# Patch embedding, linear attention and top-two routed experts over eight batches

A Trainium2 kernel in raw Bass, and a series of changes to it. Each change is traced through the code, then its result is given.

The kernel runs as a software pipeline of steps from -2 to 8, with steps 2 to 5 in a `Fori` loop. Step `i` builds tokens for batch `i + 2`, normalises and projects keys and values for batch `i + 1`, does attention, second norm and routing for batch `i`, and runs the experts for batch `i - 1`. Each engine has its own instruction order, and counting semaphores with per-batch targets order the engines against each other. The eight PSUM banks are reused by many products, so many waits exist only to show that a bank has been read. The last steps drop the finished stages, start the last batch's experts already in step 7, and use other banks through `drain` and `last_step`.

## The inputs

The reference program's inputs, by name, type and shape:

~~~text
x: float32 [8, 64, 128, 64]
L0_tok_W: float32 [64, 1152]
L0_attn_w_qkv: float32 [64, 1536]
L0_attn_w_out: float32 [512, 64]
L0_attn_b_out: float32 [64]
L0_ffn_router_w1: float32 [64, 32]
L0_ffn_router_b1: float32 [32]
L0_ffn_router_w2: float32 [32, 6]
L0_ffn_router_b2: float32 [6]
L0_ffn_expert_w1: float32 [6, 64, 64]
L0_ffn_expert_b1: float32 [6, 64]
L0_ffn_expert_w2: float32 [6, 64, 64]
L0_ffn_expert_b2: float32 [6, 64]
L0_ffn_expert_w3: float32 [6, 64, 64]
L0_ffn_expert_b3: float32 [6, 64]
~~~

## The kernel

This version passes the check below. Parts that the changes do not touch are left out, as marked.

~~~python
from contextlib import ExitStack
import numpy as np
import concourse.bass as bass
from concourse import mybir
F32 = mybir.dt.float32
F32R = mybir.dt.float32r
ALU = mybir.AluOpType
ACT = mybir.ActivationFunctionType
AX = mybir.AxisListType
B, C, T, V = 8, 64, 128, 64
PATCH, STRIDE = 16, 8
NP = (T + STRIDE - PATCH) // STRIDE + 1
FREQ = PATCH // 2 + 1
D = 64
TOK = V * NP
P = 128
NT = TOK // P
CH = 512
NK = CH // P
H = 8
E = 6
PAIRS = E // 2
UNITS = PAIRS * 2
RH = 32
EPS = 1e-5
CG = 4
FOLD_K = CG * 2 * FREQ
WROWS = 32
FOLD_PARTS = (("fold", PATCH * CG), ("wfold", C // CG * D))
FIRST_PARTS = (("ident", P), ("wkv", 2 * H * D))
HEADS_PARTS = (("wqT", 4 * D), ("wo", 4 * D))
REST_PARTS = (("w1", E * D), ("w2", PAIRS * P), ("w3", PAIRS * D), ("rw1", P), ("b_out", D),
              ("b1", PAIRS), ("b2", PAIRS), ("rb1", 1), ("rw2", E), ("rb2", E),
              ("b3", D), ("sel", PAIRS * P), ("lower", E * E), ("halves", 2))
def width(parts):
    return sum(w for _, w in parts)
# ... lines 37 to 43 left out
    def __init__(self, register, scale, offset):
        self.register, self.scale, self.offset = register, scale, offset
    def __add__(self, n):
        return Count(self.register, self.scale, self.offset + n)
    def __sub__(self, n):
        return self + -n
    def __mul__(self, n):
        return Count(self.register, self.scale * n, self.offset * n)
    __rmul__ = __mul__
def value(n):
    return n.register * n.scale + n.offset if isinstance(n, Count) else n
def drain(i):
    return not isinstance(i, Count) and i >= B - 1
def last_step(i):
    return not isinstance(i, Count) and i == B
# ... lines 59 to 82 left out
def build(nc, x, fold_in, first_in, heads_in, rest_in, out):
    with ExitStack() as ctx:
        def sb(name, shape, dt=F32):
            return ctx.enter_context(nc.sbuf_tensor(name, shape, dt))
        def sem(name):
            return ctx.enter_context(nc.semaphore(name))
        bank = [ctx.enter_context(nc.psum_tensor(f"bank{n}", [P, CH], F32)) for n in range(8)]
# ... lines 90 to 96 left out
        def z2_ps(u, i):
            return bank[0] if drain(i) and u % 2 else bank[5]
# ... lines 99 to 102 left out
        def outturn_ps(i):
            return bank[3] if last_step(i) else bank[2] if drain(i) else bank[6]
# ... lines 105 to 189 left out
        taps_dram = nc.dram_tensor("taps_dram", [PATCH, C, D], F32, kind="Internal").ap()
# ... lines 191 to 250 left out
        LN_VAR = NT + 5
        LN_NORMED = NT + 9
        LN_STEPS = LN_NORMED + 2
        ROUTE_STEPS = 20
        def wait(eng, s, count):
            if isinstance(count, Count) or count > 0:
                eng.wait_ge(s, value(count))
        def steps(eng, step):
            step(-2, True, False, False, False)
            step(-1, True, True, False, False)
            step(0, True, True, True, False)
            step(1, True, True, True, True)
            with eng.Fori(0, B - 4) as n:
                step(Count(n, 1, 2), True, True, True, True)
            step(B - 2, False, True, True, True)
            step(B - 1, False, False, True, True)
            step(B, False, False, False, True)
        def patches_of(b):
            return xt_first if not isinstance(b, Count) and b == 0 else xt
        def group(tile):
            return (tile % NK) * 2 + tile // NK
        block = ctx.enter_context(nc.Block())
        @block.sync
        def _(sp):
# ... lines 275 to 300 left out
            load_x(1)
            def step(i, do_t, do_a, do_b, do_c, more=True):
                if do_t and do_a and more:
                    sp.wait_ge(tok_done, value(i + 3))
# ... lines 305 to 323 left out
        def _(pe):
# ... lines 325 to 354 left out
            def tokens(b, part):
                if part == 0:
                    pe.wait_ge(x_loaded, value(64 * b + 64))
                for n in (2 * part, 2 * part + 1):
                    half, s = n // 4, n % 4
                    for c in range(2):
                        last = pe.matmul(tok_ps[64 * c:64 * c + 64, :], tap[:, half, s, :],
                                         patches_of(b)[:, 8 * c + half:8 * c + half + 8, s, :],
                                         start=(n == 0), stop=(n == 7))
                if part == 3:
                    last.then_inc(tok_done, 1)
            def scaled_products(b):
                pe.wait_ge(moment_copied, value(b + 1))
                pe.wait_ge(squared, value(2 * NT * b + 2 * NT))
                for h in range(H):
                    last = pe.matmul(u_ps[64 * (h % 2):64 * (h % 2) + 64, (h // 2) * D:(h // 2 + 1) * D],
                                     moment[:, h * D:(h + 1) * D], vo[:, h % 2, h // 2, :],
                                     start=True, stop=True)
                last.then_inc(u_done, 1)
            def gate_matrix(b):
                pe.wait_ge(u_copied, value(b + 1))
                for q in range(4):
                    last = pe.matmul(g_ps[:, 0:D], qkT[:, q].rearrange("p c i -> p (c i)"),
                                     u_sb[:, q, :], start=(q == 0), stop=(q == 3))
                last.then_inc(g_done, 1)
            def attention(b):
                pe.wait_ge(g_split, value(2 * b + 2))
                for n in range(NT):
                    for g in (g_h, g_l):
                        last = pe.matmul(y_ps[:, group(n) * D:(group(n) + 1) * D],
                                         xnT[:, n * P:(n + 1) * P], g[:, :],
                                         start=(g is g_h), stop=(g is g_l))
                last.then_inc(y_done, 1)
            def step(i, do_t, do_a, do_b, do_c):
                t, a, b, c = i + 2, i + 1, i, i - 1
                def turn_h():
                    pe.wait_ge(hT_ready, value(a + 1))
                    wait(pe, squared, 2 * NT * a)
                    for k in range(NK):
                        last = pe.transpose(hturn_ps[:, k * P:(k + 1) * P], hT[:, k * P:(k + 1) * P],
                                            ident_sb[:, :])
                    last.then_inc(h_turned, 1)
                def turn_weights():
                    if not isinstance(c, Count) and c in (0, B - 1):
                        pe.wait_ge(route, ROUTE_STEPS * (c + 1))
                    for k in range(NK):
                        last = pe.transpose(wturn_ps[0:2 * WROWS, k * P:(k + 1) * P],
                                            wsplit[:, 2 * k:2 * k + 2, :].bitcast(F32), ident_sb[:, :])
                    last.then_inc(w_turned, 1)
                def first(u, c=c):
                    pair, ch = u // 2, u % 2
                    if u == 0:
                        wait(pe, hid2_ready, UNITS * c)
                    elif u == 1 and drain(i) and c == b:
                        pe.wait_ge(hidw_ready, UNITS * c)
                    elif u == 1:
                        wait(pe, out_ready, c)
                    elif u == 2:
                        wait(pe, outT_ready, c)
                    else:
                        pe.wait_ge(hid1_ready, value(UNITS * c + u - 2))
                    for w in (w1_h, w1_l):
                        last = pe.matmul(f_ps[u % 3][:, :], w[:, pair * P:(pair + 1) * P],
                                         fT[:, ch * CH:(ch + 1) * CH],
                                         start=(w is w1_h), stop=(w is w1_l))
                    last.then_inc(z1_done, 1)
                def second(u, c=c):
                    if u < 2:
                        pe.wait_ge(hid1_ready, value(UNITS * c + 4))
                    if drain(i):
                        pe.wait_ge(hid2_ready, UNITS * c + max(u - 1, 0))
                    elif u > 0:
                        pe.wait_ge(hid2_ready, value(UNITS * c + u))
                    pe.matmul(z2_ps(u, i)[:, :], w2_sb[:, u // 2, :], hid1[u][:, :],
                              start=True, stop=True).then_inc(z2_done, 1)
                def spread(u):
                    pair, ch = u // 2, u % 2
                    if u == 0:
                        pe.wait_ge(hid1_ready, value(UNITS * c + 5))
                        pe.wait_ge(wT_ready, value(c + 1))
                    elif not last_step(i):
                        pe.wait_ge(hidw_ready, value(UNITS * c + (u - 1 if drain(i) else u)))
                    elif u == 3:
                        pe.wait_ge(out_ready, c)
                    elif u == 4:
                        pe.wait_ge(hid2_ready, UNITS * B)
                    r = slice(WROWS * ch, WROWS * ch + 2 * E)
                    pe.matmul(wb_ps(u, i)[:, :], sel_r[r, pair * P:(pair + 1) * P], wT[r, :],
                              start=True, stop=True).then_inc(wb_done, 1)
                def third(pair):
                    if pair == 0:
                        pe.matmul(z3_ps[:, :], b3_st[:, :], wT[:, :], start=True, stop=False)
                    pe.wait_ge(hidw_ready, value(UNITS * c + 2 * pair + 2))
                    for ch in range(2):
                        pe.matmul(z3_ps[64 * ch:64 * ch + 64, :], w3_sb[:, pair, :],
                                  hidw[(2 * pair + ch) % 4][:, :], start=False,
                                  stop=(pair == PAIRS - 1)).then_inc(z3_done, 1)
                def turn_out():
                    pe.wait_ge(outT_ready, value(c + 1))
                    if drain(i):
                        pe.wait_ge(h2_ready, B)
                    for k in range(NK):
                        last = pe.transpose(outturn_ps(i)[:, k * P:(k + 1) * P], outT[:, k * P:(k + 1) * P],
                                            ident_sb[:, :])
                    last.then_inc(out_turned, 1)
                def turn_f():
                    pe.wait_ge(lnb, value(LN_STEPS * b + LN_STEPS))
                    if do_c:
                        pe.wait_ge(wT_ready, value(c + 1))
                    else:
                        pe.wait_ge(hT_ready, b + 3)
                    for ch in range(2):
                        for k in range(NK):
                            last = pe.transpose(fturn_ps[ch][:, k * P:(k + 1) * P],
                                                f_split[:, group(ch * NK + k), :].bitcast(F32),
                                                ident_sb[:, :])
                        last.then_inc(f_turned, 1)
                def router_hidden():
                    pe.wait_ge(fT_ready, value(2 * b + 2))
# ... lines 474 to 478 left out
                def logits():
# ... lines 480 to 483 left out
                    last.then_inc(logits_done, 1)
                def turn_xn():
                    pe.wait_ge(lna, value(LN_STEPS * a + LN_STEPS))
                    if do_b:
                        pe.wait_ge(u_copied, value(b + 1))
                    for ch in range(2):
                        for k in range(NK):
                            last = pe.transpose(xturn_ps[ch][:, k * P:(k + 1) * P],
                                                xn_split[:, group(ch * NK + k), :].bitcast(F32),
                                                ident_sb[:, :])
                        last.then_inc(xn_turned, 1)
                def keys(n):
                    for half in range(2):
                        m = 2 * n + half
                        if m == 0:
                            pe.wait_ge(xnT_ready, value(2 * a + 2))
                        elif m == 2:
                            if do_b:
                                pe.wait_ge(h2_ready, value(b + 1))
                        elif m >= 3:
                            pe.wait_ge(squared, value(2 * NT * a + m - 2))
                        for w in (wkv_h, wkv_l):
                            last = pe.matmul(bank[m % 3][:, :], xnT[:, n * P:(n + 1) * P],
                                             w[:, half * H:(half + 1) * H, :],
                                             start=(w is wkv_h), stop=(w is wkv_l))
                        last.then_inc(kv_done, 1)
                def moments(n, a=a):
                    if n == 0:
                        if do_b:
                            pe.wait_ge(route, value(ROUTE_STEPS * b + 1))
                    pe.wait_ge(scaled_ready, value(NT * a + n + 2))
                    for tile in (n, n + 1):
                        r = 64 * (tile % 2)
                        pe.matmul(moment_ps[r:r + 64, :], xn[:, group(tile), :], scaled[tile % 4][:, :, :],
                                  start=(n == 0), stop=(n == NT - 2)).then_inc(moment_done, 1)
                if not do_a and do_t:
                    for part in range(4):
                        tokens(t, part)
                    return
                if not do_a and not do_b:
                    turn_weights()
                    second(4)
                    second(5)
                    for u in range(UNITS):
                        spread(u)
                    for pair in range(PAIRS):
                        third(pair)
                    turn_out()
                    return
                if do_a:
                    turn_h()
                if not do_b:
                    head_products()
                    for part in range(4):
                        tokens(t, part)
                    pe.wait_ge(prep, PREP_STEPS)
                if do_b and not do_c:
                    moments(NT - 2, b)
                    tokens(t, 0)
                    pe.wait_ge(prep_act, 4)
                    scaled_products(b)
                    tokens(t, 1)
                    gate_matrix(b)
                    tokens(t, 2)
                    attention(b)
                    turn_xn()
                    tokens(t, 3)
                    for n in range(4):
                        keys(n)
                    turn_f()
                    keys(4)
                    router_hidden()
                    keys(5)
                    logits()
                    keys(6)
                    moments(0)
                    keys(7)
                    moments(2)
                    moments(4)
                    return
                if do_c:
                    turn_weights()
                    first(0)
                    first(1)
                    moments(NT - 2, b)
                    first(2)
                    scaled_products(b)
                    first(3)
                    gate_matrix(b)
                    first(4)
                    attention(b)
                if do_c:
                    first(5)
                if drain(i):
                    for u in range(3):
                        second(u)
                        spread(u)
                    turn_f()
                    second(3)
                    spread(3)
                    router_hidden()
                    third(0)
                    second(4)
                    spread(4)
                    logits()
                    second(5)
                    spread(5)
                    third(1)
                    third(2)
                    first(0, b)
                    first(1, b)
                    turn_out()
                    for u in range(2, UNITS):
                        first(u, b)
                    for u in range(4):
                        second(u, b)
                    return
                turn_xn()
                if do_c:
                    second(0)
                    spread(0)
                keys(0)
                if do_c:
                    second(1)
                keys(1)
                if do_c:
                    spread(1)
                    second(2)
                if do_b:
                    turn_f()
                if do_c:
                    spread(2)
                keys(2)
                if do_c:
                    third(0)
                if do_b:
                    router_hidden()
                keys(3)
                if do_c:
                    second(3)
                    spread(3)
                if do_b:
                    logits()
                    pe.wait_ge(rh_ready, value(2 * b + 2))
                if do_t and do_c:
                    tokens(t, 0)
                keys(4)
                if do_c:
                    third(1)
                    second(4)
                    spread(4)
                if do_t and do_c:
                    tokens(t, 1)
                keys(5)
                moments(0)
                if do_t and do_c:
                    tokens(t, 2)
                if do_c:
                    second(5)
                    spread(5)
                keys(6)
                if do_t and do_c:
                    tokens(t, 3)
                keys(7)
                if do_c:
                    third(2)
                moments(2)
                if do_c:
                    turn_out()
                moments(4)
            steps(pe, step)
        @block.scalar
        def _(act):
            act.dma_start(first_all[:, :], first_in).then_inc(first_loaded, 16)
            act.wait_ge(taps_mul, 1)
            nc.scalar.activation(taps_sb[:, :], f_ps[0][:, :], ACT.Copy).then_inc(taps_copied, 1)
            act.wait_ge(prep_turned, 1)
            nc.scalar.activation(wkvT[:, :, :, :], f_ps[2][:, :].rearrange(
                "p (a q j) -> p a q j", a=2, q=4), ACT.Copy).then_inc(prep_act, 1)
            def copy_heads():
                act.wait_ge(prep_mul, 2)
                nc.scalar.activation(qkT[:, :, :, :], bank[4][:, 0:4 * D].rearrange(
                    "p (q i) -> p q i", q=4).unsqueeze(2).broadcast_to([P, 4, 2, D]), ACT.Copy,
                    scale=1.0 / TOK).then_inc(prep_act, 1)
                for n in range(2):
                    nc.scalar.activation(vo[:, n], bank[5 + n][:, 0:4 * D].rearrange(
                        "p (q o) -> p q o", q=4), ACT.Copy).then_inc(prep_act, 1)
            def step(i, do_t, do_a, do_b, do_c):
                t, a, b, c = i + 2, i + 1, i, i - 1
                def square(n):
                    for half in range(2):
                        m = 2 * n + half
                        act.wait_ge(kv_done, value(2 * NT * a + m + 1))
                        if half == 0:
                            wait(act, reduced, NT * a + n - 3)
                        nc.scalar.activation(squares[n % 4][:, half * H:(half + 1) * H, :],
                                             bank[m % 3][:, :].rearrange("p (h d) -> p h d", d=D),
                                             ACT.Square).then_inc(squared, 1)
                def std(n):
                    act.wait_ge(varred, value(NT * a + n + 2))
                    nc.scalar.activation(stdprod[:, n:n + 2, :], varprod[:, n:n + 2, :],
                                         ACT.Sqrt).then_inc(std_ready, 1)
                def relu1(u, c=c):
                    act.wait_ge(z1_done, value(UNITS * c + u + 1))
                    wait(act, z2_done, UNITS * (c - 1) + u + 1)
                    nc.scalar.activation(hid1[u][:, :], f_ps[u % 3][:, :], ACT.Relu,
                                         bias=b1_sb[:, u // 2:u // 2 + 1]).then_inc(hid1_ready, 1)
                def relu2(u, c=c):
                    act.wait_ge(z2_done, value(UNITS * c + u + 1))
                    wait(act, hidw_ready, UNITS * (c - 1) + u + 1)
                    nc.scalar.activation(hid2[u][:, :], z2_ps(u, i)[:, :], ACT.Relu,
                                         bias=b2_sb[:, u // 2:u // 2 + 1]).then_inc(hid2_ready, 1)
                def keep_h2():
                    wait(act, out_ready, c)
                    nc.scalar.activation(h2_keep[:, :, :], h2[:, :, :], ACT.Copy).then_inc(h2_kept, 1)
                def router_exp(count, dst, src):
                    act.wait_ge(route, value(ROUTE_STEPS * b + count))
                    nc.scalar.activation(rt[dst][:, :, :], rt[src][:, :, :], ACT.Exp).then_inc(route_exp, 1)
                def copy_f():
                    for ch in range(2):
                        act.wait_ge(f_turned, value(2 * b + ch + 1))
                        nc.scalar.activation(fT[:, ch * CH:(ch + 1) * CH], fturn_ps[ch][:, :],
                                             ACT.Copy).then_inc(fT_ready, 1)
                def router_relu():
                    for ch in range(2):
                        act.wait_ge(rh_done, value(2 * b + ch + 1))
                        wait(act, logits_done, b)
                        nc.scalar.activation(rhid[:, ch * CH:(ch + 1) * CH], rh_ps[ch][0:RH, :], ACT.Relu,
                                             bias=rb1_sb[:, 0:1]).then_inc(rh_ready, 1)
                def copy_out():
                    act.wait_ge(z3_done, value(UNITS * c + UNITS))
                    wait(act, out_turned, c)
                    nc.scalar.activation(outT[:, :], z3_ps[:, :], ACT.Copy).then_inc(outT_ready, 1)
                def copy_tokens():
                    act.wait_ge(tok_done, value(t + 1))
                    wait(act, h_turned, t)
                    nc.scalar.activation(hT[:, :].rearrange("p (k a v) -> p a k v", k=NK, a=2),
                                         tok_ps[:, :].rearrange("p (a k v) -> p a k v", k=NK, a=2),
                                         ACT.Copy).then_inc(hT_ready, 1)
                def norm_std(chain, count, st, ready):
                    act.wait_ge(chain, value(count + LN_VAR))
                    nc.scalar.activation(st["std"][:, :], st["var"][:, :], ACT.Sqrt).then_inc(ready, 1)
                if do_a:
                    act.wait_ge(h_turned, value(a + 1))
                    wait(act, bias_added, a)
                    wait(act, lna, LN_STEPS * a)
                    nc.scalar.activation(h_tok[:, :, :], hturn_ps[:, :].rearrange("p (g o) -> p g o", o=D),
                                         ACT.Copy).then_inc(h_ready, 1)
                if do_b and not do_c:
                    norm_std(lna, LN_STEPS * a, lnst["a"], lna_std)
                if do_c:
                    act.wait_ge(w_turned, value(c + 1))
                    wait(act, z3_done, UNITS * c)
                    nc.scalar.activation(wT[:, :], wturn_ps[0:2 * WROWS, :], ACT.Copy).then_inc(wT_ready, 1)
                if do_c and do_b:
                    relu1(0)
                    relu1(1)
                if do_b:
                    act.wait_ge(moment_done, value(NT * b + NT))
                    wait(act, u_done, b)
                    nc.scalar.activation(moment[:, :], moment_ps[:, :], ACT.Copy).then_inc(moment_copied, 1)
                if do_b:
                    act.wait_ge(u_done, value(b + 1))
                    wait(act, g_done, b)
                    nc.scalar.activation(u_sb[:, :, :], u_ps[:, 0:4 * D].rearrange(
                        "p (q o) -> p q o", q=4), ACT.Copy).then_inc(u_copied, 1)
                if do_a and (do_c or not do_b):
                    norm_std(lna, LN_STEPS * a, lnst["a"], lna_std)
                if do_a and not do_b:
                    copy_heads()
                if do_c and not do_b:
                    relu2(4)
                    relu2(5)
                if do_c:
                    keep_h2()
                if do_c and not do_b:
                    copy_out()
                    return
                if do_t and not do_a:
                    copy_tokens()
                    return
                if do_c:
                    for u in range(2, 6):
                        relu1(u)
                if drain(i):
                    relu2(0)
                    relu2(1)
                    norm_std(lnb, LN_STEPS * b, lnst["b"], lnb_std)
                    relu2(2)
                    copy_f()
# ... lines 774 to 779 left out
                    for u in range(3):
                        relu1(u, b)
                    router_exp(14, "exp2", "shifted2")
                    for u in range(3, UNITS):
                        relu1(u, b)
                    for u in range(4):
                        relu2(u, b)
                    return
                for ch in range(2):
                    act.wait_ge(xn_turned, value(2 * a + ch + 1))
                    nc.scalar.activation(xnT[:, ch * CH:(ch + 1) * CH], xturn_ps[ch][:, :],
                                         ACT.Copy).then_inc(xnT_ready, 1)
                if do_b and not do_c:
                    square(0)
                    norm_std(lnb, LN_STEPS * b, lnst["b"], lnb_std)
                    copy_tokens()
                    square(1)
# ... lines 797 to 809 left out
                    std(6)
                    return
                if do_c:
                    relu2(0)
                if do_b:
                    norm_std(lnb, LN_STEPS * b, lnst["b"], lnb_std)
                square(0)
                if do_c:
# ... lines 818 to 851 left out
        def _(pool):
            pool.wait_ge(rest_loaded, 16)
            def step(i, do_t, do_a, do_b, do_c):
                a = i + 1
                if do_a:
                    pool.wait_ge(h_ready, value(a + 1))
                    wait(pool, h2_ready, a)
                    nc.gpsimd.tensor_tensor(h_bias[:, :, :], h_tok[:, :, :],
                                            bout_bc[:, :].unsqueeze(1).broadcast_to([P, NT, D]),
                                            ALU.add).then_inc(bias_added, 1)
                    for n in range(NT):
                        pool.wait_ge(rstd_ready, value((NT * a + 2 * (n // 2) + 2)))
                        wait(pool, moment_done, NT * a + n - 3)
                        nc.gpsimd.tensor_tensor(
                            scaled[n % 4][:, :, :],
                            xn[:, group(n), :].unsqueeze(1).broadcast_to([P, H, D]),
                            rstd_kv[:, n, :].unsqueeze(2).broadcast_to([P, H, D]),
                            ALU.mult).then_inc(scaled_ready, 1)
            steps(pool, step)
        @block.vector
        def _(dve):
# ... lines 873 to 907 left out
            def norm_stats(src, st, chain, base):
                for g in range(NT):
                    vec.bn_stats(st["stats"][:, g, :], src[:, g, :]).then_inc(chain, 1)
                dve.wait_ge(chain, value(base + NT))
                s = st["stats"]
                vec.tensor_tensor(st["diff"][:, :], s[:, :, 1], s[:, :, 4], ALU.subtract).then_inc(chain, 1)
                vec.tensor_tensor(st["m2"][:, :], s[:, :, 2], s[:, :, 5], ALU.add).then_inc(chain, 1)
                dve.wait_ge(chain, value(base + NT + 2))
                vec.scalar_tensor_tensor(st["diff2"][:, :], st["diff"][:, :], D / 4.0, st["diff"][:, :],
                                         ALU.mult, ALU.mult).then_inc(chain, 1)
                dve.wait_ge(chain, value(base + NT + 3))
                vec.tensor_tensor(st["var"][:, :], st["m2"][:, :], st["diff2"][:, :], ALU.add).then_inc(chain, 1)
                dve.wait_ge(chain, value(base + NT + 4))
                vec.tensor_scalar(st["var"][:, :], st["var"][:, :], 1.0 / D, EPS, ALU.mult,
                                  ALU.add).then_inc(chain, 1)
                vec.scalar_tensor_tensor(st["mean"][:, :], st["diff"][:, :], -0.5, s[:, :, 1], ALU.mult,
                                         ALU.add).then_inc(chain, 1)
                dve.wait_ge(chain, value(base + NT + 6))
                vec.tensor_tensor(centred[:, :, :], src[:, :, :], bcast_d(st["mean"][:, :]),
                                  ALU.subtract).then_inc(chain, 1)
            def norm(dst, split, st, chain, base, std_sem, std_count):
                dve.wait_ge(std_sem, value(std_count))
                vec.reciprocal(st["rstd"][:, :], st["std"][:, :]).then_inc(chain, 1)
                dve.wait_ge(chain, value(base + NT + 8))
                vec.tensor_tensor(dst[:, :, :], centred[:, :, :], bcast_d(st["rstd"][:, :]),
                                  ALU.mult).then_inc(chain, 1)
                dve.wait_ge(chain, value(base + LN_NORMED))
                vec.tensor_copy(split[:, :, 0:D], dst[:, :, :]).then_inc(chain, 1)
                dve.wait_ge(chain, value(base + LN_NORMED + 1))
                vec.tensor_tensor(split[:, :, D:2 * D], dst[:, :, :], split[:, :, 0:D].bitcast(F32),
                                  ALU.subtract).then_inc(chain, 1)
            def routing(b, part):
                base = ROUTE_STEPS * b
                done = [(0, 3, 14)[part]]
                def then(ins):
                    ins.then_inc(route, 1)
                    done[0] += 1
                def settle():
                    dve.wait_ge(route, value(base + done[0]))
# ... lines 947 to 965 left out
                    other = rt["prob"][:, :, :].unsqueeze(2).broadcast_to([P, NT, E, E])
                    own = rt["prob"][:, :, :].unsqueeze(3).broadcast_to([P, NT, E, E])
                    then(vec.tensor_tensor(above[:, :, :, :], other, own, ALU.is_gt))
                    then(vec.tensor_tensor(equal[:, :, :, :], other, own, ALU.is_equal))
                    then(vec.tensor_reduce(rs["pmax"][:, :], rt["prob"][:, :, :], AX.X, ALU.max))
                    settle()
                    then(vec.tensor_tensor(before[:, :, :, :], equal[:, :, :, :], lower_bc[:, :].rearrange(
                        "p (i j) -> p i j", i=E).unsqueeze(1).broadcast_to([P, NT, E, E]), ALU.mult))
                    settle()
                    then(vec.tensor_tensor(outrank[:, :, :, :], above[:, :, :, :], before[:, :, :, :], ALU.add))
                    settle()
                    then(vec.tensor_reduce(rt["rank"][:, :, :], outrank[:, :, :, :], AX.X, ALU.add))
                    settle()
                    then(vec.tensor_scalar(rt["chosen"][:, :, :], rt["rank"][:, :, :], 1.5, None, ALU.is_lt))
                    then(vec.tensor_tensor(rt["shifted2"][:, :, :], rt["prob"][:, :, :], bcast_e(rs["pmax"][:, :]),
                                           ALU.subtract))
                else:
                    dve.wait_ge(route_exp, value(2 * b + 2))
                    wait(dve, w_turned, b)
                    then(vec.tensor_tensor(rt["kept"][:, :, :], rt["exp2"][:, :, :], rt["chosen"][:, :, :],
                                           ALU.mult))
                    settle()
                    then(vec.tensor_reduce(rs["sum2"][:, :], rt["kept"][:, :, :], AX.X, ALU.add))
                    settle()
                    then(vec.reciprocal(rs["rsum2"][:, :], rs["sum2"][:, :]))
                    settle()
                    then(vec.tensor_tensor(rt["weight"][:, :, :], rt["kept"][:, :, :], bcast_e(rs["rsum2"][:, :]),
                                           ALU.mult))
                    settle()
                    parts = wsplit[:, :, 0:4 * E].rearrange("p g (r q e) -> p g r q e", r=2, q=2)
                    twice = rt["weight"][:, :, :].unsqueeze(2).broadcast_to([P, NT, 2, E])
                    then(vec.tensor_copy(parts[:, :, :, 0, :], twice))
                    settle()
                    then(vec.tensor_tensor(parts[:, :, :, 1, :], twice, parts[:, :, :, 0, :].bitcast(F32),
                                           ALU.subtract))
                    assert done[0] == ROUTE_STEPS
            def step(i, do_t, do_a, do_b, do_c):
                a, b, c = i + 1, i, i - 1
                def reduce(n):
                    dve.wait_ge(squared, value(2 * NT * a + 2 * n + 2))
                    vec.tensor_reduce(sumsq[:, n, :], squares[n % 4][:, :, :], AX.X,
                                      ALU.add).then_inc(reduced, 1)
                def vars_of(n):
                    dve.wait_ge(reduced, value(NT * a + n + 2))
                    vec.tensor_scalar(variance[:, n:n + 2, :], sumsq[:, n:n + 2, :], 1.0 / D, EPS,
                                      ALU.mult, ALU.add).then_inc(varred, 1)
                    dve.wait_ge(varred, value(NT * a + n + 1))
                    vec.tensor_tensor(varprod[:, n:n + 2, :], variance[:, n:n + 2, 0:H],
                                      variance[:, n:n + 2, H:2 * H], ALU.mult).then_inc(varred, 1)
                def rstd(n):
                    dve.wait_ge(std_ready, value((NT // 2) * a + n // 2 + 1))
                    vec.reciprocal(rstd_kv[:, n:n + 2, :], stdprod[:, n:n + 2, :]).then_inc(rstd_ready, 2)
                def weigh(u):
                    dve.wait_ge(hid2_ready, value(UNITS * c + u + 1))
                    dve.wait_ge(wb_done, value(UNITS * c + u + 1))
                    wait(dve, z3_done, UNITS * c + u - 3)
                    vec.tensor_tensor(hidw[u % 4][:, :], hid2[u][:, :], wb_ps(u, i)[:, :],
                                      ALU.mult).then_inc(hidw_ready, 1)
                def output():
                    dve.wait_ge(out_turned, value(c + 1))
                    dve.wait_ge(h2_kept, value(c + 1))
                    wait(dve, out_stored, 32 * c)
                    vec.tensor_tensor(out_sb[:, :, :, :].rearrange("p c k o -> p k c o"),
                                      outturn_ps(i)[:, :].rearrange("p (k c o) -> p k c o", k=NK, c=2),
                                      h2_keep[:, :, :].rearrange("p (k c) o -> p k c o", c=2),
                                      ALU.add).then_inc(out_ready, 1)
                if do_a:
                    dve.wait_ge(h_ready, value(a + 1))
                    norm_stats(h_tok, lnst["a"], lna, LN_STEPS * a)
                def split_g():
                    dve.wait_ge(g_done, value(b + 1))
                    wait(dve, y_done, b)
                    vec.tensor_copy(g_h[:, :], g_ps[:, 0:D]).then_inc(g_split, 1)
                    dve.wait_ge(g_split, value(2 * b + 1))
                    vec.tensor_tensor(g_l[:, :], g_ps[:, 0:D], g_h[:, :].bitcast(F32),
                                      ALU.subtract).then_inc(g_split, 1)
                def norm_a():
                    wait(dve, moment_done, NT * a)
                    wait(dve, scaled_ready, NT * a)
                    norm(xn, xn_split, lnst["a"], lna, LN_STEPS * a, lna_std, a + 1)
                def add_attention():
                    dve.wait_ge(y_done, value(b + 1))
                    dve.wait_ge(bias_added, value(b + 1))
                    wait(dve, h2_kept, b)
                    vec.tensor_tensor(h2[:, :, :], y_ps[:, :].rearrange("p (g o) -> p g o", o=D),
                                      h_bias[:, :, :], ALU.add).then_inc(h2_ready, 1)
                    dve.wait_ge(h2_ready, value(b + 1))
                    norm_stats(h2, lnst["b"], lnb, LN_STEPS * b)
                def norm_b():
                    wait(dve, f_turned, 2 * b)
                    norm(f_tok, f_split, lnst["b"], lnb, LN_STEPS * b, lnb_std, b + 1)
                if do_b and not do_c:
                    norm_a()
                    split_g()
                    add_attention()
                    reduce(0)
                    norm_b()
                    reduce(1)
                    vars_of(0)
                    reduce(2)
                    rstd(0)
                    reduce(3)
                    vars_of(2)
                    reduce(4)
                    rstd(2)
                    reduce(5)
                    vars_of(4)
                    routing(b, 0)
                    rstd(4)
                    reduce(6)
                    routing(b, 1)
                    reduce(7)
                    vars_of(6)
                    routing(b, 2)
                    rstd(6)
                    return
                if do_b:
                    split_g()
                if do_a:
                    norm_a()
                if do_b:
                    add_attention()
                if do_c:
                    weigh(0)
                if do_b:
                    norm_b()
                if do_c:
                    weigh(1)
                if not do_a:
                    if do_c:
                        weigh(2)
                        weigh(3)
                    if do_b:
                        routing(b, 0)
                    if do_c:
                        weigh(4)
                        weigh(5)
                    if do_b:
                        routing(b, 1)
                    if do_c:
                        output()
                    if do_b:
                        routing(b, 2)
                    return
                reduce(0)
                if do_c:
                    weigh(2)
                reduce(1)
                vars_of(0)
                reduce(2)
                rstd(0)
                reduce(3)
                vars_of(2)
                if do_c:
                    weigh(3)
                rstd(2)
                if do_b:
                    routing(b, 0)
                reduce(4)
                if do_b:
                    routing(b, 1)
                if do_c:
                    weigh(4)
                reduce(5)
                vars_of(4)
                if do_b:
                    routing(b, 2)
                if do_c:
                    weigh(5)
                reduce(6)
                rstd(4)
                reduce(7)
                vars_of(6)
                rstd(6)
                if do_c:
                    output()
            steps(dve, step)
PREP_STEPS = 17
def kernel(**inputs):
# ... lines 1145 to 1187 left out
    for name, array in laid.items():
        array = np.ascontiguousarray(array)
        arrays[f"in_{name}"] = array
        args.append(nc.dram_tensor(f"in_{name}", array.shape, F32, kind="ExternalInput").ap())
    out = nc.dram_tensor("out", (B, TOK, D), F32, kind="ExternalOutput").ap()
# ... lines 1193 to 1196 left out
~~~

## The check

Each version is built for the chip and then run in the instruction-level simulator with its race detector on. The run must end, and the outputs must be finite and agree with the reference within bounds. A version can fail by a data race (a PSUM bank conflict among them), a semaphore race, a deadlock, NaN or inf, wrong values, a read of memory that it has not written, or a refusal by the build. The simulator fills memory that was never written with NaN and refuses most reads of bytes that still belong to an earlier tile.

## Change 1, to the kernel above

~~~diff
--- before.py
+++ after.py
@@ -981,7 +981,6 @@
                                            ALU.subtract))
                 else:
                     dve.wait_ge(route_exp, value(2 * b + 2))
-                    wait(dve, w_turned, b)
                     then(vec.tensor_tensor(rt["kept"][:, :, :], rt["exp2"][:, :, :], rt["chosen"][:, :, :],
                                            ALU.mult))
                     settle()
~~~

The change removes the vector engine's wait on `w_turned` at the start of the last part of `routing`. Two things are to be checked: whether the `wb_done` waits in `weigh` already order the previous batch's `turn_weights` reads before the new writes to `wsplit`, and whether that ordering holds in every step that runs `routing(b, 2)`, the first and the draining ones included.

Take step 3, where `b` is 3 and `c` is 2. `turn_weights` reads `wsplit` in four transposes, and the last raises `w_turned` to 3. The scalar engine's copy into `wT` waits for that 3 and raises `wT_ready` to 3. `spread(0)` waits for this and raises `wb_done` from 12 to 13. `weigh(0)` waits for 13 on the vector queue, ahead of the `parts` writes of `routing(b, 2)`. The Trainium skill's TensorE page has matmuls complete in program order and counts a transpose as one, so all four reads are over by then.

In step 0 `routing(b, 2)` has no `weigh` before it. There the old `wait` emitted nothing for a count of 0, and `do_c` has been false so far, so no `turn_weights` precedes it. Steps 1 to 6 issue `weigh(0)` to `weigh(4)` before `routing(b, 2)`; step 7 issues all six. Step 8 routes nothing. Each `weigh(0)` already implies the removed count.

Verdict: it passes the check.

Result: the version passed the check.

## Change 2, to the kernel above

~~~diff
--- before.py
+++ after.py
@@ -605,14 +605,13 @@
                 keys(0)
                 if do_c:
                     second(1)
+                    spread(1)
                 keys(1)
                 if do_c:
-                    spread(1)
                     second(2)
+                    spread(2)
                 if do_b:
                     turn_f()
-                if do_c:
-                    spread(2)
                 keys(2)
                 if do_c:
                     third(0)
~~~

The change issues `spread(1)` before `keys(1)` and `spread(2)` before `turn_f` in the general tensor-engine step. Two things are to be checked: whether the `hidw_ready` counts that both calls wait for can be reached without the work now queued behind them, and whether the banks of `wb_ps` and `fturn_ps` are free of unread data when `spread(2)` and `turn_f` write them.

`spread(1)` waits for `hidw_ready` at 6c + 1, from `weigh(0)`. That needs `spread(0)` and `relu2(0)`, which the scalar engine issues before `square(0)`, so `keys(1)` is not in the chain. `spread(2)` waits for 6c + 2, from `weigh(1)` behind `norm_b`. `norm_b` asks `f_turned` only for the earlier batches' 2b, and its `norm_std` precedes `square(0)`. `weigh(1)` also needs `relu2(1)`, which `second(2)` awaits ahead of `turn_f` in both orders, behind the same set of calls. Both counts come without `turn_f`.

In the kernel above, `spread(1)` follows `keys(1)` and `spread(2)` follows `turn_f`, each waiting only for a `hidw_ready` count; the first does not depend on `square(1)`, nor the second on `copy_f`. A shared bank would have lost unread data there, and that kernel passes the race detector, so the banks are disjoint. The awaited `weigh` calls have read the earlier `wb_ps` products. The newest `fturn_ps` product before `spread(2)` is batch b - 1's, whose copies the previous step's `router_hidden` awaited at `fT_ready` 2b.

Verdict: it passes the check.

Result: the version passed the check.

## Change 3, to the kernel above

~~~diff
--- before.py
+++ after.py
@@ -1039,11 +1039,11 @@
                     dve.wait_ge(g_split, value(2 * b + 1))
                     vec.tensor_tensor(g_l[:, :], g_ps[:, 0:D], g_h[:, :].bitcast(F32),
                                       ALU.subtract).then_inc(g_split, 1)
-                def norm_a():
+                if do_a:
                     wait(dve, moment_done, NT * a)
                     wait(dve, scaled_ready, NT * a)
                     norm(xn, xn_split, lnst["a"], lna, LN_STEPS * a, lna_std, a + 1)
-                def add_attention():
+                if do_b:
                     dve.wait_ge(y_done, value(b + 1))
                     dve.wait_ge(bias_added, value(b + 1))
                     wait(dve, h2_kept, b)
@@ -1051,44 +1051,11 @@
                                       h_bias[:, :, :], ALU.add).then_inc(h2_ready, 1)
                     dve.wait_ge(h2_ready, value(b + 1))
                     norm_stats(h2, lnst["b"], lnb, LN_STEPS * b)
-                def norm_b():
+                if do_c:
+                    weigh(0)
+                if do_b:
                     wait(dve, f_turned, 2 * b)
                     norm(f_tok, f_split, lnst["b"], lnb, LN_STEPS * b, lnb_std, b + 1)
-                if do_b and not do_c:
-                    norm_a()
-                    split_g()
-                    add_attention()
-                    reduce(0)
-                    norm_b()
-                    reduce(1)
-                    vars_of(0)
-                    reduce(2)
-                    rstd(0)
-                    reduce(3)
-                    vars_of(2)
-                    reduce(4)
-                    rstd(2)
-                    reduce(5)
-                    vars_of(4)
-                    routing(b, 0)
-                    rstd(4)
-                    reduce(6)
-                    routing(b, 1)
-                    reduce(7)
-                    vars_of(6)
-                    routing(b, 2)
-                    rstd(6)
-                    return
-                if do_b:
-                    split_g()
-                if do_a:
-                    norm_a()
-                if do_b:
-                    add_attention()
-                if do_c:
-                    weigh(0)
-                if do_b:
-                    norm_b()
                 if do_c:
                     weigh(1)
                 if not do_a:
~~~

The change inlines `norm_a`, `add_attention` and `norm_b` as guarded blocks and removes the separate vector-engine sequence for step 0 and the call sequence after it. Two things are to be checked: whether the general order meets the scalar and tensor engines' waits in step 0, and whether `g_split` reaches the count that `attention` waits for in every batch.

In step 0, `a` is 1 and `b` is 0. After `norm_stats`, the block under `if do_a:` asks for `moment_done` 8, `scaled_ready` 8 and `lna_std` 2. `moments(NT - 2, b)` runs early in the tensor branch, the scaling belongs to step -1, and the scalar engine issues that `norm_std` before its `moment` copy, so this block ends. The block under `if do_b:` then waits for `y_done` 1, which `attention(0)` raises.

`attention(0)` waits for `g_split` at 2b + 2 = 2. Both increments stand in `split_g`, which is local to the vector engine's `step`. The removed lines held both of its calls, and the new body defines it without calling it. `gate_matrix(0)` raises `g_done` to 1, but `g_split` stays 0.

The tensor engine stops there, with `turn_xn` queued behind. The vector engine stops at `y_done`, before writing `h2`. The pool waits for `h2_ready` 1, and the scalar engine for `xn_turned` 3, which stands at 2 from step -1. None of the four can move.

Verdict: it deadlocks.

Result: the version deadlocked.

~~~text
DeadlockException: Deadlock detected!
simulate(): machine quiescent with 40 timeline(s) still parked — deadlock:
  core 0 I-1415: parked on SemWait { wait: SyncWait { sync_type: semaphore, id: 120, ant_name: Some("xn_turned"), wait_mode: sem_ge_imm, wait_value: Some(3), wait_reg: None }, receive_overhead_ns: 8 }
  core 0 I-1417: parked on DeviceAcquire { device: Engine { engine: Activation, component: WAIT_STAGE }, role: OTHER, parts: DeviceParts { mask: 65535, mode: 0 } }
  core 0 I-1419: parked on DeviceAcquire { device: Engine { engine: Activation, component: WAIT_STAGE }, role: OTHER, parts: DeviceParts { mask: 65535, mode: 0 } }
  core 0 I-2106: parked on SemWait { wait: SyncWait { sync_type: semaphore, id: 136, ant_name: Some("h2_ready"), wait_mode: sem_ge_imm, wait_value: Some(1), wait_reg: None }, receive_overhead_ns: 35 }
[cut]
~~~

## Change 4, to the kernel above

~~~diff
--- before.py
+++ after.py
@@ -564,13 +564,20 @@
                 if do_c:
                     turn_weights()
                     first(0)
+                if do_b:
+                    moments(NT - 2, b)
+                if do_c:
                     first(1)
-                    moments(NT - 2, b)
+                if do_b:
+                    scaled_products(b)
+                if do_c:
                     first(2)
-                    scaled_products(b)
+                if do_b:
+                    gate_matrix(b)
+                if do_c:
                     first(3)
-                    gate_matrix(b)
                     first(4)
+                if do_b:
                     attention(b)
                 if do_c:
                     first(5)
@@ -605,14 +612,13 @@
                 keys(0)
                 if do_c:
                     second(1)
+                    spread(1)
                 keys(1)
                 if do_c:
-                    spread(1)
                     second(2)
+                    spread(2)
                 if do_b:
                     turn_f()
-                if do_c:
-                    spread(2)
                 keys(2)
                 if do_c:
                     third(0)
~~~

The change moves `moments(NT - 2, b)`, `scaled_products` and `gate_matrix` each one `first` call earlier, under `do_b`, and moves `spread(1)` and `spread(2)` ahead of `keys(1)` and `turn_f`. Two things are to be checked: whether the scalar engine can supply `moment_copied` and `u_copied` in the new order, and whether the bank `spread(2)` writes is disjoint from unread `fturn_ps` data.

The tensor queue now holds `first(0)`, `moments(NT - 2, b)`, `first(1)`, `scaled_products`, `first(2)`, `gate_matrix`, `first(3)`. The scalar queue holds `relu1(0)`, `relu1(1)`, the copy into `moment`, the copy into `u_sb`. The `moment` copy needs `moment_done` 8b + 8 and, through `relu1(1)`, `z1_done` 6c + 2; both come before `scaled_products`. The `u_sb` copy needs `u_done` b + 1, ahead of `gate_matrix`. In the kernel above `first(1)` ran with `moment_ps` sums open, `scaled_products` with `f_ps[2]` unread and `gate_matrix` with `f_ps[0]` unread, so the swapped pairs use separate banks.

The newest `fturn_ps` product when `spread(2)` writes is batch b - 1's, and the previous step's `router_hidden` awaited its copies at `fT_ready` 2b. `turn_f` then writes with `weigh(2)` still to read `wb_ps`. In the kernel above `spread(2)` followed `turn_f` with only a `hidw_ready` wait, which `copy_f` does not feed; a shared bank would have raced there. That wait needs `weigh(1)` behind `norm_b`, which asks `f_turned` only for 2b, and `relu2(1)`, which `second(2)` awaits before `turn_f` in both orders. `spread(1)` waits for `weigh(0)`, whose `relu2(0)` the scalar engine issues before `square(0)`, so it needs no `keys(1)`; in the kernel above it followed `keys(1)` without awaiting `square(1)`, so those banks are separate too.

Verdict: it passes the check.

Result: the version passed the check.
